# Layer norm, windowed attention with far-key term, and routed gated feed-forward

A Trainium2 kernel in Tile, and a series of changes to it. Each change is traced through the code, then its result is given.

The first phase normalises token tiles, projects 512-token units into q, k and v through DRAM tiles, and runs attention over head pairs; the index patterns fix `NT` = 8, `HS` = 4, `KC` = 4 and `PU` = 4. Generators (`norms`, `fill`, `routes`) are advanced a piece at a time between attention steps, and `later` defers a store until `tick()` has run a given number of turns. Scores are multiplied by a mask, so keys outside the window score zero, and the values of the far keys, whose tiles are not scored at all, enter through a sum formed with the `ones` matmul. The second phase gathers tokens by the table that `route` built, runs each expert's gated feed-forward and scatters rows back to `out`. Engines are ordered by dependencies the framework tracks on tiles, slots and DRAM tensors, so a store counts only once its callback has issued it.

## The inputs

The reference program's inputs, by name, type and shape:

~~~text
L0_attn_x: float32 [8, 1024, 512]
L0_attn_Wq: float32 [512, 512]
L0_attn_bq: float32 [512]
L0_attn_Wk: float32 [512, 512]
L0_attn_bk: float32 [512]
L0_attn_Wv: float32 [512, 512]
L0_attn_bv: float32 [512]
L0_ffn_w_router: float32 [512, 32]
L0_ffn_w_gate: float32 [32, 512, 512]
L0_ffn_w_up: float32 [32, 512, 512]
L0_ffn_w_down: float32 [32, 512, 512]
~~~

## The kernel

This version passes the check below.

~~~python
from contextlib import ExitStack
import concourse.bass as bass
import concourse.tile as tile
from concourse import mybir
from concourse.masks import make_identity
from concourse._compat import with_exitstack
F32 = mybir.dt.float32
F32R = mybir.dt.float32r
I32 = mybir.dt.int32
AF = mybir.ActivationFunctionType
ALU = mybir.AluOpType
AX = mybir.AxisListType
PSUM = bass.MemoryType.PSUM
DRAM = bass.MemoryType.DRAM
P = 128
D = 32
LN_EPS = 1e-5
FAR = float(1 << 22)
@with_exitstack
def kernel_body(
    ctx: ExitStack,
    tc: tile.TileContext,
    x: bass.AP,
    wqkv: list,
    bqk: bass.AP,
    bv: bass.AP,
    w_router: bass.AP,
    w_gate: bass.AP,
    w_up: bass.AP,
    w_down: bass.AP,
    out: bass.AP,
    B: int,
):
    nc = tc.nc
    T, E = x.shape
    S = T // B
    NE = w_router.shape[1]
    FF = w_gate.shape[2]
    NT = S // P
    KC = E // P
    FC = FF // P
    NCK = E // D
    TPB = P // NCK
    U = 512
    NU = T // U
    PU = U // P
    HS = NT // 2
    C = -(-5 * T // (4 * NE))
    QN = -(-C // P)
    QROWS = [min(P, C - q * P) for q in range(QN)]
    ROWS = P * NE * QN
    scale = D ** -0.5
    const = ctx.enter_context(tc.tile_pool(name="const", bufs=1))
    dram = ctx.enter_context(tc.tile_pool(name="dram", bufs=1, space=DRAM))
    xn_d = dram.tile([T, E], F32, name="xn_d")
    tab_d = dram.tile([ROWS, 2], I32, name="tab_d")
    ident = const.tile([P, P], F32, name="ident")
    make_identity(nc, ident)
    ones = const.tile([P, P], F32, name="ones")
    nc.gpsimd.memset(ones, 1.0)
    eps = const.tile([P, 1], F32, name="eps")
    nc.gpsimd.memset(eps, LN_EPS)
    mask = const.tile([P, 3 * P], F32, name="mask")
    nc.gpsimd.memset(mask, 1.0)
    nc.gpsimd.affine_select(
        out=mask[:, 0:P], in_=mask[:, 0:P], pattern=[[1, P]], compare_op=ALU.is_ge,
        fill=0.0, base=0, channel_multiplier=-1,
    )
    nc.gpsimd.affine_select(
        out=mask[:, 2 * P :], in_=mask[:, 2 * P :], pattern=[[-1, P]], compare_op=ALU.is_gt,
        fill=0.0, base=0, channel_multiplier=1,
    )
    tri = mask[:, 0:P]
    eid = const.tile([P, NE], F32, name="eid")
    nc.gpsimd.iota(
        eid, pattern=[[1, NE]], base=-NE, channel_multiplier=0, allow_small_or_imprecise_dtypes=True
    )
    pair = const.tile([P, B * NT, 2], I32, name="pair")
    pair_f = pair.bitcast(F32)
    nc.gpsimd.iota(pair[:, :, 0], pattern=[[P, B * NT]], base=0, channel_multiplier=1)
    row_i = const.tile([P, B * NT], I32, name="row_i")
    count = const.tile([P, NE], F32, name="count")
    nc.gpsimd.memset(count, 0.0)
    far_keys = const.tile([P, HS, 2, 2], F32, name="far_keys")
    nc.gpsimd.memset(far_keys, float(S - 3 * P))
    nc.gpsimd.memset(far_keys[:, 0, :, 0], float(S - 2 * P))
    nc.gpsimd.memset(far_keys[:, HS - 1, :, 1], float(S - 2 * P))
    tab_rows = tab_d.rearrange("(p r) c -> p r c", p=P)
    def load_raw(pool, w, name):
        t = pool.tile([P, KC, E], F32, tag="raw", name=f"raw_{name}")
        nc.sync.dma_start(out=t, in_=w.rearrange("(k p) f -> p k f", p=P))
        return t
    def split(pool, tag, name, raw):
        hi = pool.tile([P, KC, E], F32R, tag=f"{tag}h", name=f"{name}_h")
        lo = pool.tile([P, KC, E], F32R, tag=f"{tag}l", name=f"{name}_l")
        for h in range(2):
            ks = slice(h * KC // 2, (h + 1) * KC // 2)
            nc.scalar.copy(hi[:, ks], raw[:, ks])
            nc.vector.tensor_sub(lo[:, ks], raw[:, ks], hi[:, ks].bitcast(F32))
        return hi, lo
    with ExitStack() as ph:
        wp = ph.enter_context(tc.tile_pool(name="wqkv", bufs=1))
        xp = ph.enter_context(tc.tile_pool(name="xp", bufs=2))
        xtp = ph.enter_context(tc.tile_pool(name="xtp", bufs=1))
        stg = ph.enter_context(tc.tile_pool(name="stg", bufs=2))
        stk = ph.enter_context(tc.tile_pool(name="stk", bufs=2))
        vp = ph.enter_context(tc.tile_pool(name="vp", bufs=2))
        prob = ph.enter_context(tc.tile_pool(name="prob", bufs=2))
        ptp = ph.enter_context(tc.tile_pool(name="ptp", bufs=1))
        rout = ph.enter_context(tc.tile_pool(name="rout", bufs=1))
        small = ph.enter_context(tc.tile_pool(name="small", bufs=3))
        ps_s = ph.enter_context(tc.tile_pool(name="ps_s", bufs=3, space=PSUM))
        ps_t = ph.enter_context(tc.tile_pool(name="ps_t", bufs=2, space=PSUM))
        ps_o = ph.enter_context(tc.tile_pool(name="ps_o", bufs=1, space=PSUM))
        ps_m = ph.enter_context(tc.tile_pool(name="ps_m", bufs=2, space=PSUM))
        waiting = []
        turn = [0]
        def later(fn, turns):
            waiting.append((turn[0] + turns, fn))
        def tick():
            turn[0] += 1
            for item in [w for w in waiting if w[0] <= turn[0]]:
                waiting.remove(item)
                item[1]()
        mv_of = {}
        def load_x(b, t, name):
            xt = xp.tile([P, E], F32, tag="x", name=f"{name}_{b}_{t}", bufs=3)
            nc.sync.dma_start(out=xt, in_=x[b * S + t * P : b * S + (t + 1) * P, :])
            return xt
        def stats(b, tiles):
            if b not in mv_of:
                mv_of[b] = small.tile([P, NT, 2], F32, tag="mv", name=f"mv_{b}", bufs=2)
            xt = load_x(b, tiles[0], "xs")
            for t in tiles:
                nxt = load_x(b, t + 1, "xs") if t < tiles[-1] else None
                yield
                st = small.tile([P, 6], F32, tag="st", name=f"st_{b}_{t}")
                nc.vector.bn_stats(st, xt)
                nc.vector.bn_aggr(mv_of[b][:, t, :], st)
                xt = nxt
            ts = slice(tiles[0], tiles[-1] + 1)
            yield
            nc.scalar.activation(mv_of[b][:, ts, 1], mv_of[b][:, ts, 1], AF.Sqrt, bias=eps)
            yield
            nc.vector.reciprocal(mv_of[b][:, ts, 1], mv_of[b][:, ts, 1])
        def norm(b, tiles):
            mv = mv_of[b]
            xt = load_x(b, tiles[0], "xl")
            store = None
            for t in tiles:
                if store:
                    store()
                nxt = load_x(b, t + 1, "xl") if t < tiles[-1] else None
                yield
                xn = xp.tile([P, E], F32, tag="xn", name=f"xn_{b}_{t}")
                nc.vector.tensor_scalar(
                    xn, xt, mv[:, t, 0:1], mv[:, t, 1:2], ALU.subtract, ALU.mult
                )
                nc.gpsimd.tensor_add(xt, xt, xn)
                rows = slice(b * S + t * P, b * S + (t + 1) * P)
                def store(rows=rows, xn=xn, xt=xt):
                    nc.sync.dma_start(out=xn_d[rows, :], in_=xn)
                    nc.sync.dma_start(out=out[rows, :], in_=xt)
                xt = nxt
            yield
            store()
            normed[0] += len(tiles)
        normed = [0]
        def layer_norm(b, tiles):
            yield from stats(b, tiles)
            yield from norm(b, tiles)
        TR, MM = 109, 216
        def all_norms():
            for b in range(1, B):
                yield from layer_norm(b, range(NT))
        norms = all_norms()
        w_sb = []
        routes = []
        lg_of = {}
        qk_of, v_of = {}, {}
        xh = xtp.tile([P, KC, U], F32R, name="xh")
        xl = xtp.tile([P, KC, U], F32R, name="xl")
        xn_of = {}
        def load_xn(u, t):
            if u < NU:
                xn = xp.tile([P, E], F32, tag="xr", name=f"xr_{u}_{t}")
                nc.sync.dma_start(out=xn, in_=xn_d[u * U + t * P : u * U + (t + 1) * P, :])
                xn_of[u, t] = xn
        def transposes(u, t):
            if u < NU:
                xn = xn_of.pop((u, t))
                pt = ps_m.tile([P, KC, P], F32, tag="m", name=f"ptx_{u}_{t}")
                for k in range(KC):
                    nc.tensor.transpose(pt[:, k, :], xn[:, k * P : (k + 1) * P], ident)
                ts = slice(t * P, (t + 1) * P)
                nc.vector.tensor_copy(xh[:, :, ts], pt)
                nc.vector.tensor_sub(xl[:, :, ts], pt, xh[:, :, ts].bitcast(F32))
        def need(u):
            while normed[0] < (u + 1) * U // P and u < NU:
                next(norms, None)
        def project(u):
            b, n0 = u * U // S, u * U % S // P
            if u == 0:
                for t in range(PU):
                    load_xn(0, t)
                    yield 0
                    transposes(0, t)
                    yield 3 * MM
            if b not in lg_of:
                lg_of[b] = rout.tile([P, NT, NE], F32, tag="lg", name=f"lg_{b}", bufs=2)
            pl = ps_m.tile([2 * NE, U], F32, tag="m", name=f"pl_{u}")
            for k in range(KC):
                for j, r in enumerate((xh, xl)):
                    nc.tensor.matmul(
                        pl, wr_sb[:, k, :], r[:, k, :],
                        start=(k == 0 and j == 0), stop=(k == KC - 1 and j == 1),
                    )
                if k % 2:
                    yield 4 * MM
            lt = stg.tile([2 * NE, U], F32, tag="vs", name=f"lt_{u}", bufs=1)
            nc.scalar.copy(lt, pl)
            qk_of[u] = []
            for i in range(2):
                qk_d = dram.tile([2, E, U], F32, name=f"qk_{u}_{i}")
                qk_of[u].append(qk_d)
                wh, wl = w_sb[i]
                for cb in range(KC):
                    fs = slice(cb * P, (cb + 1) * P)
                    pm = ps_m.tile([P, U], F32, tag="m", name=f"pm_{u}_{i}_{cb}")
                    for k in range(KC):
                        for j, (l, r) in enumerate(((wh, xh), (wh, xl), (wl, xh))):
                            nc.tensor.matmul(
                                pm, l[:, k, fs], r[:, k, :],
                                start=(k == 0 and j == 0), stop=(k == KC - 1 and j == 2),
                            )
                        if k == KC - 1:
                            st = stg.tile([P, 2, U], F32R, tag="st", name=f"st_{u}_{i}_{cb}")
                            bias = bqk_sb[:, i, cb : cb + 1]
                            nc.vector.tensor_scalar_add(st[:, 0], pm, bias)
                            nc.vector.scalar_tensor_tensor(
                                st[:, 1], pm, bias, st[:, 0].bitcast(F32), ALU.add, ALU.subtract
                            )
                            later(lambda o=qk_d[:, fs, :].rearrange("h p t -> p h t"), s=st.bitcast(F32):
                                  nc.sync.dma_start(out=o, in_=s), 4)
                        yield 3 * MM
            pg = ps_m.tile([P, PU, 2, NE], F32, tag="m", name=f"pg_{u}")
            for t in range(PU):
                nc.tensor.transpose(
                    pg[:, t].rearrange("p h e -> p (h e)"), lt[:, t * P : (t + 1) * P],
                    ident[: 2 * NE, : 2 * NE],
                )
            lg = lg_of[b][:, n0 : n0 + PU, :]
            nc.scalar.copy(lg, pg[:, :, 1, :])
            nc.vector.tensor_tensor(lg, lg, pg[:, :, 0, :], ALU.add)
            yield 3 * MM
            need(u + 1)
            wh, wl = w_sb[2]
            v_d = dram.tile([U, E], F32, name=f"v_{u}")
            v_of[u] = v_d
            for t in range(PU):
                load_xn(u + 1, t)
                ts = slice(t * P, (t + 1) * P)
                pm = ps_m.tile([P, E], F32, tag="m", name=f"pv_{u}_{t}")
                for k in range(KC):
                    for j, (l, r) in enumerate(((xh, wh), (xh, wl), (xl, wh))):
                        nc.tensor.matmul(
                            pm, l[:, k, ts], r[:, k, :],
                            start=(k == 0 and j == 0), stop=(k == KC - 1 and j == 2),
                        )
                    if k == KC - 1:
                        vs = stg.tile([P, E], F32, tag="vs", name=f"vs_{u}_{t}", bufs=1)
                        nc.vector.tensor_tensor(vs, pm, bv_sb, ALU.add)
                        later(lambda o=v_d[ts, :], s=vs: nc.sync.dma_start(out=o, in_=s), 4)
                    yield 3 * MM
                transposes(u + 1, t)
                yield KC * TR + (6 * MM if t == PU - 1 else 0)
            if n0 + PU == NT:
                routes.append(route(b))
        def route(b):
            lg = lg_of.pop(b)
            def wide(v):
                return v.unsqueeze(2).to_broadcast([P, NT, NE])
            red = small.tile([P, NT], F32, tag="red", name=f"red_{b}", bufs=1)
            nc.vector.tensor_reduce(red, lg, AX.X, ALU.max)
            yield
            pr = rout.tile([P, NT, NE], F32, tag="pr", name=f"pr_{b}")
            nc.gpsimd.tensor_tensor(pr, lg, wide(red), ALU.subtract)
            yield
            nc.scalar.activation(pr, pr, AF.Exp)
            yield
            nc.vector.tensor_reduce(red, pr, AX.X, ALU.add)
            yield
            nc.vector.reciprocal(red, red)
            nc.gpsimd.tensor_tensor(pr, pr, wide(red), ALU.mult)
            yield
            gate = small.tile([P, NT], F32, tag="gate", name=f"gate_{b}", bufs=1)
            nc.vector.tensor_reduce(gate, pr, AX.X, ALU.max)
            cols = slice(b * NT, (b + 1) * NT)
            nc.gpsimd.tensor_copy(pair_f[:, cols, 1], gate)
            hot = rout.tile([P, NT, NE], F32, tag="hot", name=f"hot_{b}")
            eids = eid.unsqueeze(1).to_broadcast([P, NT, NE])
            yield
            nc.vector.tensor_tensor(hot, pr, wide(gate), ALU.is_equal)
            nc.gpsimd.tensor_tensor(hot, hot, eids, ALU.mult)
            yield
            top = small.tile([P, NT], F32, tag="top", name=f"top_{b}", bufs=1)
            nc.vector.tensor_reduce(top, hot, AX.X, ALU.min)
            yield
            nc.vector.tensor_tensor(hot, eids, wide(top), ALU.is_equal)
            yield
            before = rout.tile([P, NT, NE], F32, tag="before", name=f"before_{b}")
            nc.gpsimd.tensor_copy(before[:, 0, :], count)
            for t in range(1, NT):
                nc.gpsimd.tensor_add(before[:, t, :], before[:, t - 1, :], hot[:, t - 1, :])
            nc.gpsimd.tensor_add(count, before[:, NT - 1, :], hot[:, NT - 1, :])
            yield
            yield
            ps = ps_m.tile([P, NT, NE], F32, tag="m", name=f"pos_{b}")
            psf = ps.rearrange("p t e -> p (t e)")
            nc.tensor.matmul(psf, tri, hot.rearrange("p t e -> p (t e)"), start=True, stop=False)
            nc.tensor.matmul(psf, ones, before.rearrange("p t e -> p (t e)"), start=False, stop=True)
            nc.vector.tensor_tensor(hot, hot, ps, ALU.mult)
            yield
            pos = small.tile([P, NT], F32, tag="pos", name=f"pos_{b}", bufs=1)
            nc.vector.tensor_reduce(pos, hot, AX.X, ALU.add)
            yield
            nq = NE * QN
            row = small.tile([P, NT], F32, tag="row", name=f"row_{b}", bufs=1)
            add = small.tile([P, QN + 1, NT], F32, tag="add", name=f"add_{b}", bufs=1)
            for q in range(1, QN):
                nc.vector.tensor_scalar(
                    add[:, q], pos, q * P + 0.5, float(1 - P * nq), ALU.is_gt, ALU.mult
                )
            nc.vector.tensor_scalar(add[:, QN], pos, C + 0.5, FAR, ALU.is_gt, ALU.mult)
            nc.vector.tensor_scalar_mul(add[:, 0], pos, float(nq))
            nc.vector.tensor_scalar_mul(row, top, float(QN))
            yield
            for q in range(QN + 1):
                nc.gpsimd.tensor_add(row, row, add[:, q])
            nc.gpsimd.tensor_copy(row_i[:, cols], row)
            for t in range(b * NT, (b + 1) * NT):
                yield
                nc.gpsimd.indirect_dma_start(
                    out=tab_d[:, :],
                    out_offset=bass.IndirectOffsetOnAxis(ap=row_i[:, t : t + 1], axis=0),
                    in_=pair[:, t, :],
                    in_offset=None,
                    bounds_check=ROWS - 1,
                    oob_is_err=False,
                )
        class Pair:
            pass
        def g_of(s, g):
            h, t = g // 2, g % 2 * HS + s
            return h, t, max(t - 1, 0), min(t + 2, NT)
        def fetch(n):
            u, t = n // PU, n % PU
            pr = Pair()
            pr.n = n
            pr.raw = []
            for i, parts in enumerate(((0, 0, 1), (0, 1, 0))):
                raw = stk.tile([3 * D, NCK, P], F32, tag="raw", name=f"raw_{n}_{i}")
                src = qk_of[u][i][:, :, t * P : (t + 1) * P].rearrange("h (c d) t -> h d c t", d=D)
                for s, part in enumerate(parts):
                    nc.sync.dma_start(out=raw[s * D : (s + 1) * D], in_=src[part])
                pr.raw.append(raw)
            pr.v = vp.tile([P, 2 * NT, D], F32, tag="v", name=f"v_{n}", bufs=3)
            nc.sync.dma_start(
                out=pr.v,
                in_=v_of[u][t * P : (t + 1) * P, :].rearrange(
                    "(hb ti) (c d) -> (ti c) hb d", ti=TPB, d=D
                ),
            )
            return pr
        def relay(pr, piece):
            i, h = piece % 2, piece // 2
            if h == 0:
                o = stk.tile([3 * D, 2 * NT, P], F32R, tag=f"qk{i}", name=f"qk_{pr.n}_{i}")
                pr.qk.append(o)
            src = pr.raw[i].rearrange("p c (hb ti) -> p hb ti c", ti=TPB)
            dst = pr.qk[i].rearrange("p hb (ti c) -> p hb ti c", ti=TPB)
            hs = slice(h * NT, (h + 1) * NT)
            nc.vector.tensor_copy(dst[:, hs], src[:, hs])
        def far_values(pr):
            v4 = pr.v.rearrange("p (h t) d -> p t h d", h=2)
            rest = vp.tile([P, HS, 2, 2, D], F32, tag="rest", name=f"rest_{pr.n}", bufs=1)
            def r(t):
                return rest[:, t % HS, :, t // HS, :]
            add = nc.gpsimd.tensor_add
            nc.gpsimd.tensor_copy(r(NT - 3), v4[:, NT - 1])
            for t in range(NT - 4, -1, -1):
                add(r(t), r(t + 1), v4[:, t + 2])
            nc.gpsimd.tensor_copy(r(NT - 2), v4[:, 0])
            for t in range(2, NT - 2):
                add(r(t), r(t), r(NT - 2))
                add(r(NT - 2), r(NT - 2), v4[:, t - 1])
            add(r(NT - 1), r(NT - 2), v4[:, NT - 3])
            pr.rest = rest
        def far_sums(pr):
            ps = ps_m.tile([P, HS * 4 * D], F32, tag="m", name=f"psr_{pr.n}")
            nc.tensor.matmul(
                ps, ones, pr.rest.rearrange("p s h f d -> p (s h f d)"), start=True, stop=True
            )
            pr.rs = vp.tile([P, HS * 4, D], F32, tag="rs", name=f"rs_{pr.n}")
            nc.scalar.copy(pr.rs, ps.rearrange("p (a d) -> p a d", d=D))
        W3 = 3 * P
        def scores(pr, s, g):
            h, t, j0, j1 = g_of(s, g)
            w = (j1 - j0) * P
            if g == 0:
                pr.p[s] = prob.tile([P, 4, W3], F32, tag="p", name=f"p_{pr.n}_{s}", bufs=3)
                pr.mx[s] = small.tile([P, 4], F32, tag="mx", name=f"mx_{pr.n}_{s}")
            ps = ps_s.tile([P, W3], F32, tag="s", name=f"s_{pr.n}_{s}_{g}")
            nc.tensor.matmul(
                ps[:, :w], pr.qk[0][:, h * NT + t, :], pr.qk[1][:, h * NT + j0 : h * NT + j1, :],
                start=True, stop=True,
            )
            m0 = (j0 - t + 1) * P
            nc.vector.tensor_tensor_reduce(
                pr.p[s][:, g, W3 - w : W3], ps[:, :w], mask[:, m0 : m0 + w],
                scale=scale, scalar=0.0, op0=ALU.mult, op1=ALU.max,
                accum_out=pr.mx[s][:, g : g + 1],
            )
            if g == 3:
                nc.vector.tensor_scalar_mul(pr.nm[:, s * 4 : s * 4 + 4], pr.mx[s], -1.0)
        def exps(pr, s, g):
            _, _, j0, j1 = g_of(s, g)
            w = (j1 - j0) * P
            pg = pr.p[s][:, g, W3 - w : W3]
            c = slice(s * 4 + g, s * 4 + g + 1)
            nc.scalar.activation(pg, pg, AF.Exp, bias=pr.nm[:, c], accum_out=pr.den[:, c])
        PTN = [2, 3, 3, 2, 1]
        def roles(s):
            yield -1, (s - 1 if s else HS), (2 if s > 1 else s), (range(4) if s else (1, 3))
            yield 0, s, (0, 1, 1, 1)[s], range(4)
            yield 1, s + 1, 0, (range(4) if s < HS - 1 else (0, 2))
        last_filled = [NU * PU]
        def transposed(pr, s, r):
            dj, k, place, gs = list(roles(s))[r]
            if pr.pT is None:
                pr.pT = [
                    ptp.tile([P, 4, n * P], F32, tag=f"pT{i}", name=f"pT_{pr.n}_{i}")
                    for i, n in enumerate(PTN)
                ]
            pt = ps_t.tile([P, 4, P], F32, tag="t", name=f"t_{pr.n}_{s}_{r}")
            for g in gs:
                _, t, j0, j1 = g_of(s, g)
                c = W3 - (j1 - t - dj) * P
                nc.tensor.transpose(pt[:, g, :], pr.p[s][:, g, c : c + P], ident)
            g0, gd = gs[0], gs[1] - gs[0]
            o = pr.pT[k][:, g0::gd, place * P : (place + 1) * P]
            copy = nc.vector.tensor_copy if r == 1 and pr.n >= last_filled[0] else nc.scalar.copy
            copy(o, pt[:, g0::gd, :])
        def values(pr, k):
            if pr.o is None:
                pr.o = ps_o.tile([P, HS * P], F32, tag="o", name=f"o_{pr.n}")
            n = PTN[k]
            for g in range(4):
                h, half = g // 2, g % 2
                j = k + half * HS if k < HS else HS - half
                q0 = max(k - 1, 0) if k < HS else (HS - 1) * (1 - half)
                nc.tensor.matmul(
                    pr.o[g * D : (g + 1) * D, q0 * P : (q0 + n) * P],
                    pr.v[:, h * NT + j, :], pr.pT[k][:, g, :],
                    start=(k == 0), stop=(k == HS), skip_group_check=True,
                    tile_position=(0, g * D),
                )
        def finish_a(pr):
            pr.oT = vp.tile([P, HS * P], F32, tag="oT", name=f"oT_{pr.n}", bufs=1)
            nc.scalar.copy(pr.oT, pr.o)
            nc.scalar.activation(pr.em, pr.nm, AF.Exp)
            den = pr.den
            ef = small.tile([P, HS * 4], F32, tag="ef", name=f"ef_{pr.n}")
            nc.gpsimd.tensor_tensor(ef, pr.em, far_keys.rearrange("p s h f -> p (s h f)"), ALU.mult)
            nc.gpsimd.tensor_add(den, den, ef)
            wide = [P, HS * 4, D]
            nc.gpsimd.tensor_tensor(pr.rs, pr.rs, pr.em.unsqueeze(2).to_broadcast(wide), ALU.mult)
        def finish_b(pr):
            pr.rd = small.tile([P, HS * 4], F32, tag="rd", name=f"rd_{pr.n}")
            nc.vector.reciprocal(pr.rd, pr.den)
            ps = ps_m.tile([P, HS * 4, D], F32, tag="m", name=f"av_{pr.n}")
            for s in range(HS):
                nc.tensor.transpose(
                    ps[:, s * 4 : s * 4 + 4, :].rearrange("p g d -> p (g d)"),
                    pr.oT[:, s * P : (s + 1) * P], ident,
                )
            wide = [P, HS * 4, D]
            nc.vector.tensor_tensor(pr.rs, ps, pr.rs, ALU.add)
            nc.gpsimd.tensor_tensor(pr.rs, pr.rs, pr.rd.unsqueeze(2).to_broadcast(wide), ALU.mult)
            o = pr.rs.rearrange("p (a f) d -> p a f d", f=2)
            bs = pr.base.rearrange("p (f s) (h d) -> p f (s h) d", f=2, d=D)
            for f in range(2):
                nc.gpsimd.tensor_add(bs[:, f], bs[:, f], o[:, :, f, :])
            later(lambda o=pr.rows, s=pr.base: nc.sync.dma_start(out=o, in_=s), 12)
        def load_base(pr):
            n = pr.n
            b, hp = n // NT, n % NT
            pr.rows = out[b * S : (b + 1) * S, hp * 2 * D : (hp + 1) * 2 * D].rearrange(
                "(t p) d -> p t d", p=P
            )
            pr.base = vp.tile([P, NT, 2 * D], F32, tag="base", name=f"base_{n}", bufs=2)
            nc.sync.dma_start(out=pr.base, in_=pr.rows)
        first = layer_norm(0, range(PU))
        for _ in range(PU):
            next(first)
        raws = []
        for i, w in enumerate(wqkv[:2]):
            raws.append(load_raw(stk, w, i))
        for _ in first:
            tick()
        for _ in range(3):
            tick()
        bqk_sb = const.tile([P, 2, KC], F32, name="bqk_sb")
        nc.sync.dma_start(out=bqk_sb, in_=bqk)
        bv_sb = const.tile([P, E], F32, name="bv_sb")
        nc.sync.dma_start(out=bv_sb, in_=bv.unsqueeze(0).to_broadcast([P, E]))
        wr_raw = rout.tile([P, KC, NE], F32, tag="pr", name="wr_raw")
        nc.sync.dma_start(out=wr_raw, in_=w_router.rearrange("(k p) e -> p k e", p=P))
        tab = stg.tile([P, NE * QN, 2], I32, tag="vs", name="tab", bufs=1)
        nc.gpsimd.memset(tab, 0)
        nc.gpsimd.iota(tab[:, :, 0], pattern=[[1, NE * QN]], base=T, channel_multiplier=NE * QN)
        nc.sync.dma_start(out=tab_rows, in_=tab)
        for i in range(2):
            w_sb.append(split(wp, f"w{i}", f"w{i}", raws[i]))
        w_sb.append(split(wp, "w2", "w2", load_raw(stk, wqkv[2], 2)))
        wr_sb = const.tile([P, KC, 2 * NE], F32R, name="wr_sb")
        nc.vector.tensor_copy(wr_sb[:, :, :NE], wr_raw)
        nc.vector.tensor_sub(wr_sb[:, :, NE:], wr_raw, wr_sb[:, :, :NE].bitcast(F32))
        rest_ln = layer_norm(0, range(PU, NT))
        for _ in project(0):
            tick()
            next(rest_ln, None)
        for _ in rest_ln:
            tick()
        for _ in range(4):
            tick()
        NPR = NU * PU
        steps = [(n, s) for n in range(NPR) for s in range(HS)]
        pairs = {}
        done = [0]
        def projects():
            for u in range(1, NU):
                yield from project(u)
                done[0] = u
        fill = projects()
        unit_cost = PU * KC * TR + 6 * MM + (KC * (2 * KC + PU) + 2 + KC) * 3 * MM
        left = [unit_cost * (NU - 1)]
        credit = [0.0]
        def filled():
            ns = next(fill, None)
            tick()
            if ns is None:
                credit[0] = 0.0
                if last_filled[0] == NPR:
                    last_filled[0] = max(pairs) + 1
                return False
            credit[0] -= ns
            left[0] -= ns
            return True
        def pace(i):
            tick()
            u = done[0] + 1
            this = max(left[0] - unit_cost * (NU - 1 - u), 0.0)
            steps_u = max(HS * PU * u - 7 - i, 1)
            steps_all = max(HS * PU * (NU - 1) - 7 - i, 1)
            credit[0] += max(left[0] / steps_all, this / steps_u) / 4
            while credit[0] > 0 and filled():
                pass
        def begin(n):
            if n < NPR:
                while done[0] < n // PU:
                    filled()
                    if done[0] == n // PU:
                        for _ in range(4):
                            tick()
                pr = pairs[n] = fetch(n)
                pr.p, pr.mx = {}, {}
                pr.pT = pr.o = None
                pr.qk = []
                pr.den = small.tile([P, HS * 4], F32, tag="den", name=f"den_{n}")
                pr.nm = small.tile([P, HS * 4], F32, tag="nm", name=f"nm_{n}")
                pr.em = small.tile([P, HS * 4], F32, tag="em", name=f"em_{n}")
        def relays(n, pieces):
            if n < NPR:
                for i in pieces:
                    relay(pairs[n], i)
        def at(i):
            return pairs[steps[i][0]], steps[i][1]
        def scores_at(i, gs):
            if i < len(steps):
                for g in gs:
                    scores(*at(i), g)
        def exps_at(i, gs):
            if i < len(steps):
                for g in gs:
                    exps(*at(i), g)
        ordered = ctx.enter_context(ExitStack())
        ordered.enter_context(tc.manual_schedule())
        last = len(steps) - 1
        def values_at(i):
            for lag, sv, ks in ((1, 3, (2, 4)), (2, 3, (3,)), (1, 1, (0,)), (1, 2, (1,))):
                if 0 <= i - lag <= last and steps[i - lag][1] == sv:
                    pv, _ = at(i - lag)
                    for k in ks:
                        values(pv, k)
                    if ks == (3,):
                        finish_a(pv)
        begin(0)
        relays(0, range(4))
        begin(1)
        relays(1, range(1))
        for i in range(2):
            scores_at(i, range(4))
        exps_at(0, range(4))
        for i in range(len(steps) + 5):
            n, s = steps[min(i, last)]
            live = i <= last
            if live:
                pr, _ = at(i)
                if s == 0:
                    far_values(pr)
                if s == 2:
                    begin(n + 2)
                    load_base(pr)
                    relays(n + 1, (3,))
                scores_at(i + 2, (0,))
                pace(i)
                exps_at(i + 1, (0,))
            values_at(i)
            if not live:
                tick()
            if live:
                transposed(pr, s, 0)
                exps_at(i + 1, (1,))
                scores_at(i + 2, (1,))
                if s == 3:
                    far_sums(pr)
                pace(i)
                if s == 3:
                    relays(n + 2, (0,))
                if s < 2:
                    relays(n + 1, (1 + s,))
                transposed(pr, s, 1)
                exps_at(i + 1, (2,))
                scores_at(i + 2, (2,))
                pace(i)
                for _ in range(4 if i < 6 else i * 6 % 7 < 6):
                    next(norms, None)
                transposed(pr, s, 2)
                exps_at(i + 1, (3,))
                scores_at(i + 2, (3,))
                pace(i)
                if routes and next(routes[0], 0) == 0:
                    routes.pop(0)
            if 0 <= i - 3 <= last and steps[i - 3][1] == HS - 1:
                finish_b(pairs.pop(steps[i - 3][0]))
        for r in routes:
            for _ in r:
                tick()
        while waiting:
            tick()
        ordered.close()
    with ExitStack() as ph:
        wsp = ph.enter_context(tc.tile_pool(name="wsp", bufs=2))
        gat = ph.enter_context(tc.tile_pool(name="gat", bufs=2))
        act = ph.enter_context(tc.tile_pool(name="act", bufs=2))
        ps_x = ph.enter_context(tc.tile_pool(name="ps_x", bufs=2, space=PSUM))
        ps_h = ph.enter_context(tc.tile_pool(name="ps_h", bufs=2, space=PSUM))
        ps_y = ph.enter_context(tc.tile_pool(name="ps_y", bufs=2, space=PSUM))
        slots = act.tile([P, NE * QN, 2], I32, tag="slots", name="slots", bufs=1)
        nc.sync.dma_start(out=slots, in_=tab_rows)
        gates = slots.bitcast(F32)
        near = act.tile([P, NE * QN], I32, tag="near", name="near", bufs=1)
        nc.vector.tensor_scalar_min(near, slots[:, :, 0], float(T - 1))
        def gather(e):
            tiles = []
            for name, src in (("xg", xn_d), ("bs", out)):
                t = gat.tile([P, QN, E], F32, tag=name, name=f"{name}_{e}")
                for q, n in enumerate(QROWS):
                    s = e * QN + q
                    nc.gpsimd.indirect_dma_start(
                        out=t[:n, q, :],
                        out_offset=None,
                        in_=src[:, :],
                        in_offset=bass.IndirectOffsetOnAxis(ap=near[:n, s : s + 1], axis=0),
                        bounds_check=T - 1,
                        oob_is_err=False,
                    )
                tiles.append(t)
            return tiles
        def inputs(e, xg):
            xh = act.tile([P, KC, C], F32R, tag="xh", name=f"exh_{e}")
            xl = act.tile([P, KC, C], F32R, tag="xl", name=f"exl_{e}")
            for k in range(KC):
                pt = ps_x.tile([P, C], F32, tag="x", name=f"px_{e}_{k}")
                for q, n in enumerate(QROWS):
                    nc.tensor.transpose(
                        pt[:, q * P : q * P + n], xg[:n, q, k * P : (k + 1) * P], ident[:n, :n]
                    )
                nc.scalar.copy(xh[:, k, :], pt)
                nc.vector.tensor_sub(xl[:, k, :], pt, xh[:, k, :].bitcast(F32))
            return xh, xl
        srcs = [(e, i) for e in range(NE) for i in range(3)]
        ws = (w_gate, w_up, w_down)
        raw_of, w_of = {}, {}
        def load_w(m):
            if m < len(srcs):
                e, i = srcs[m]
                raw_of[m] = load_raw(wsp, ws[i][e], f"e{e}_{i}")
        def split_w(m):
            if m < len(srcs):
                e, i = srcs[m]
                w_of[m] = split(wsp, f"ew{i}", f"ew{e}_{i}", raw_of.pop(m))
        got = {0: gather(0)}
        for m in range(3):
            load_w(m)
            split_w(m)
        load_w(3)
        load_w(4)
        xT = {0: inputs(0, got[0][0])}
        got[1] = gather(1)
        for e in range(NE):
            xh, xl = xT.pop(e)
            bs = got.pop(e)[1]
            wg, wu, wd = (w_of.pop(e * 3 + i) for i in range(3))
            hh = act.tile([P, FC, C], F32R, tag="hh", name=f"hh_{e}")
            hl = act.tile([P, FC, C], F32R, tag="hl", name=f"hl_{e}")
            for f in range(FC):
                fs = slice(f * P, (f + 1) * P)
                pgu = []
                for name, (wh, wl) in (("g", wg), ("u", wu)):
                    ps = ps_h.tile([P, C], F32, tag=name, name=f"p{name}_{e}_{f}")
                    for k in range(KC):
                        for j, (l, r) in enumerate(((wh, xh), (wh, xl), (wl, xh))):
                            nc.tensor.matmul(
                                ps, l[:, k, fs], r[:, k, :],
                                start=(k == 0 and j == 0), stop=(k == KC - 1 and j == 2),
                            )
                    pgu.append(ps)
                sg = act.tile([P, C], F32, tag="sg", name=f"sg_{e}_{f}")
                nc.scalar.activation(sg, pgu[0], AF.Silu)
                nc.vector.tensor_tensor(sg, pgu[1], sg, ALU.mult)
                nc.scalar.copy(hh[:, f, :], sg)
                nc.vector.tensor_sub(hl[:, f, :], sg, hh[:, f, :].bitcast(F32))
                if f < 3:
                    m = e * 3 + 3 + f
                    split_w(m)
                    load_w(m + 2)
            if e + 1 < NE:
                xT[e + 1] = inputs(e + 1, got[e + 1][0])
            for q, n in enumerate(QROWS):
                s = e * QN + q
                py = ps_y.tile([P, E], F32, tag="y", name=f"py_{e}_{q}")
                for f in range(FC):
                    for j, (l, r) in enumerate(((hh, wd[0]), (hh, wd[1]), (hl, wd[0]))):
                        nc.tensor.matmul(
                            py[:n, :], l[:, f, q * P : q * P + n], r[:, f, :],
                            start=(f == 0 and j == 0), stop=(f == FC - 1 and j == 2),
                        )
                yo = act.tile([P, E], F32, tag="yo", name=f"yo_{e}_{q}", bufs=QN)
                nc.vector.scalar_tensor_tensor(
                    yo[:n, :], py[:n, :], gates[:n, s, 1:2], bs[:n, q, :], ALU.mult, ALU.add
                )
                nc.gpsimd.indirect_dma_start(
                    out=out[:, :],
                    out_offset=bass.IndirectOffsetOnAxis(ap=slots[:n, s, 0:1], axis=0),
                    in_=yo[:n, :],
                    in_offset=None,
                    bounds_check=T - 1,
                    oob_is_err=False,
                )
            if e + 2 < NE:
                got[e + 2] = gather(e + 2)
def kernel(**inputs):
    import numpy as np
    import concourse.bacc as bacc
    from concourse.bass_utils import run_bass_kernel_spmd
    def given(name):
        return np.asarray(inputs["L0_" + name])
    def by_chunk(v):
        return v.reshape(-1, P).T
    x = given("attn_x")
    B, S, E = x.shape
    arrays = {
        "x": x.reshape(B * S, E),
        "wq": given("attn_Wq").T,
        "wk": given("attn_Wk").T,
        "wv": given("attn_Wv").T,
        "bqk": np.stack([by_chunk(given(f"attn_b{n}")) for n in "qk"], axis=1),
        "bv": given("attn_bv"),
        "w_router": given("ffn_w_router"),
        "w_gate": given("ffn_w_gate"),
        "w_up": given("ffn_w_up"),
        "w_down": given("ffn_w_down"),
    }
    arrays = {f"in_{n}_dram": np.ascontiguousarray(a) for n, a in arrays.items()}
    nc = bacc.Bacc("TRN2", target_bir_lowering=False, num_devices=1)
    args = [
        nc.dram_tensor(n, a.shape, mybir.dt.from_np(a.dtype), kind="ExternalInput").ap()
        for n, a in arrays.items()
    ]
    out = nc.dram_tensor("out_0_dram", (B * S, E), F32, kind="ExternalOutput").ap()
    with tile.TileContext(nc) as tc:
        kernel_body(
            tc, args[0], args[1:4], *args[4:], out, B
        )
    r = run_bass_kernel_spmd(nc, [arrays], core_ids=[0])
    return r.results[0]["out_0_dram"].reshape(B, S, E)
~~~

## The check

Each version is built for the chip and then run in the instruction-level simulator with its race detector on. The run must end, and the outputs must be finite and agree with the reference within bounds. A version can fail by a data race (a PSUM bank conflict among them), a semaphore race, a deadlock, NaN or inf, wrong values, a read of memory that it has not written, or a refusal by the build. The simulator fills memory that was never written with NaN and refuses most reads of bytes that still belong to an earlier tile. Tile gives a tile its slot at its first write; tiles of one tag take their slots in the order in which the code first writes them, while other ready work may be reordered; a deadlock over slots is found when the kernel is built.

## Change 1, to the kernel above

~~~diff
--- before.py
+++ after.py
@@ -85,6 +85,9 @@
     nc.gpsimd.memset(far_keys, float(S - 3 * P))
     nc.gpsimd.memset(far_keys[:, 0, :, 0], float(S - 2 * P))
     nc.gpsimd.memset(far_keys[:, HS - 1, :, 1], float(S - 2 * P))
+    tab = const.tile([P, NE * QN, 2], I32, name="tab")
+    nc.gpsimd.memset(tab, 0)
+    nc.gpsimd.iota(tab[:, :, 0], pattern=[[1, NE * QN]], base=T, channel_multiplier=NE * QN)
     tab_rows = tab_d.rearrange("(p r) c -> p r c", p=P)
     def load_raw(pool, w, name):
         t = pool.tile([P, KC, E], F32, tag="raw", name=f"raw_{name}")
@@ -124,7 +127,7 @@
                 item[1]()
         mv_of = {}
         def load_x(b, t, name):
-            xt = xp.tile([P, E], F32, tag="x", name=f"{name}_{b}_{t}", bufs=3)
+            xt = xp.tile([P, E], F32, tag="x", name=f"{name}_{b}_{t}")
             nc.sync.dma_start(out=xt, in_=x[b * S + t * P : b * S + (t + 1) * P, :])
             return xt
         def stats(b, tiles):
@@ -241,7 +244,7 @@
                                 st[:, 1], pm, bias, st[:, 0].bitcast(F32), ALU.add, ALU.subtract
                             )
                             later(lambda o=qk_d[:, fs, :].rearrange("h p t -> p h t"), s=st.bitcast(F32):
-                                  nc.sync.dma_start(out=o, in_=s), 4)
+                                  nc.sync.dma_start(out=o, in_=s), 2)
                         yield 3 * MM
             pg = ps_m.tile([P, PU, 2, NE], F32, tag="m", name=f"pg_{u}")
             for t in range(PU):
@@ -270,17 +273,17 @@
                     if k == KC - 1:
                         vs = stg.tile([P, E], F32, tag="vs", name=f"vs_{u}_{t}", bufs=1)
                         nc.vector.tensor_tensor(vs, pm, bv_sb, ALU.add)
-                        later(lambda o=v_d[ts, :], s=vs: nc.sync.dma_start(out=o, in_=s), 4)
+                        later(lambda o=v_d[ts, :], s=vs: nc.sync.dma_start(out=o, in_=s), 2)
                     yield 3 * MM
                 transposes(u + 1, t)
-                yield KC * TR + (6 * MM if t == PU - 1 else 0)
+                yield KC * TR
             if n0 + PU == NT:
                 routes.append(route(b))
         def route(b):
             lg = lg_of.pop(b)
             def wide(v):
                 return v.unsqueeze(2).to_broadcast([P, NT, NE])
-            red = small.tile([P, NT], F32, tag="red", name=f"red_{b}", bufs=1)
+            red = small.tile([P, NT], F32, tag="red", name=f"red_{b}")
             nc.vector.tensor_reduce(red, lg, AX.X, ALU.max)
             yield
             pr = rout.tile([P, NT, NE], F32, tag="pr", name=f"pr_{b}")
@@ -293,7 +296,7 @@
             nc.vector.reciprocal(red, red)
             nc.gpsimd.tensor_tensor(pr, pr, wide(red), ALU.mult)
             yield
-            gate = small.tile([P, NT], F32, tag="gate", name=f"gate_{b}", bufs=1)
+            gate = small.tile([P, NT], F32, tag="gate", name=f"gate_{b}")
             nc.vector.tensor_reduce(gate, pr, AX.X, ALU.max)
             cols = slice(b * NT, (b + 1) * NT)
             nc.gpsimd.tensor_copy(pair_f[:, cols, 1], gate)
@@ -303,7 +306,7 @@
             nc.vector.tensor_tensor(hot, pr, wide(gate), ALU.is_equal)
             nc.gpsimd.tensor_tensor(hot, hot, eids, ALU.mult)
             yield
-            top = small.tile([P, NT], F32, tag="top", name=f"top_{b}", bufs=1)
+            top = small.tile([P, NT], F32, tag="top", name=f"top_{b}")
             nc.vector.tensor_reduce(top, hot, AX.X, ALU.min)
             yield
             nc.vector.tensor_tensor(hot, eids, wide(top), ALU.is_equal)
@@ -321,12 +324,12 @@
             nc.tensor.matmul(psf, ones, before.rearrange("p t e -> p (t e)"), start=False, stop=True)
             nc.vector.tensor_tensor(hot, hot, ps, ALU.mult)
             yield
-            pos = small.tile([P, NT], F32, tag="pos", name=f"pos_{b}", bufs=1)
+            pos = small.tile([P, NT], F32, tag="pos", name=f"pos_{b}")
             nc.vector.tensor_reduce(pos, hot, AX.X, ALU.add)
             yield
             nq = NE * QN
-            row = small.tile([P, NT], F32, tag="row", name=f"row_{b}", bufs=1)
-            add = small.tile([P, QN + 1, NT], F32, tag="add", name=f"add_{b}", bufs=1)
+            row = small.tile([P, NT], F32, tag="row", name=f"row_{b}")
+            add = small.tile([P, QN + 1, NT], F32, tag="add", name=f"add_{b}")
             for q in range(1, QN):
                 nc.vector.tensor_scalar(
                     add[:, q], pos, q * P + 0.5, float(1 - P * nq), ALU.is_gt, ALU.mult
@@ -491,7 +494,7 @@
             bs = pr.base.rearrange("p (f s) (h d) -> p f (s h) d", f=2, d=D)
             for f in range(2):
                 nc.gpsimd.tensor_add(bs[:, f], bs[:, f], o[:, :, f, :])
-            later(lambda o=pr.rows, s=pr.base: nc.sync.dma_start(out=o, in_=s), 12)
+            later(lambda o=pr.rows, s=pr.base: nc.sync.dma_start(out=o, in_=s), 6)
         def load_base(pr):
             n = pr.n
             b, hp = n // NT, n % NT
@@ -644,7 +647,7 @@
                 exps_at(i + 1, (2,))
                 scores_at(i + 2, (2,))
                 pace(i)
-                for _ in range(4 if i < 6 else i * 6 % 7 < 6):
+                for _ in range(4 if i < 6 else i * 3 % 4 < 3):
                     next(norms, None)
                 transposed(pr, s, 2)
                 exps_at(i + 1, (3,))
@@ -657,7 +660,7 @@
         for r in routes:
             for _ in r:
                 tick()
-        while waiting:
+        for _ in range(8):
             tick()
         ordered.close()
     with ExitStack() as ph:
~~~

The change adds a `const` tile `tab` beside the `stg` one, gives `x` tiles two slots, shortens three `later` delays, gives route temporaries three slots, adjusts yield costs and `norms` pacing, and replaces the final `waiting` drain with eight ticks. Two things are to be checked: whether every callback in `waiting` runs before `ordered.close()`, and whether each `x` slot's last reader is issued before its next load.

`tick()` runs a callback once its turn is reached. The last `finish_b` is called at `i = last + 3`, after that step's own `tick()`, and asks for 6 turns. Steps `last + 4` and `last + 5` tick once each and `for _ in range(8)` adds eight, which makes 10. The `qk_d` and `v_d` stores ask for 2 turns, and `begin(NPR - 4)` completes the last unit by step `last - 21`, with four `pace` ticks in every step from there. `waiting` is empty at `ordered.close()`.

`stats` and `norm` have at most two `x` tiles in use at once. In `stats`, loading tile t + 1 takes the slot of t - 1, whose `bn_stats` stands one iteration earlier. In `norm`, the last reader is the `out` store inside `store()`, called just ahead of `load_x`.

Only one such generator is live at a time. `first` is exhausted before `rest_ln` exists, and the 11 yields of `rest_ln` run out within the 43 that `project(0)` makes before `need(1)` can advance `norms`. Two slots suffice.

Verdict: it passes the check.

Result: the version passed the check.

## Change 2, on top of change 1

~~~diff
--- before.py
+++ after.py
@@ -519,9 +519,6 @@
         nc.sync.dma_start(out=bv_sb, in_=bv.unsqueeze(0).to_broadcast([P, E]))
         wr_raw = rout.tile([P, KC, NE], F32, tag="pr", name="wr_raw")
         nc.sync.dma_start(out=wr_raw, in_=w_router.rearrange("(k p) e -> p k e", p=P))
-        tab = stg.tile([P, NE * QN, 2], I32, tag="vs", name="tab", bufs=1)
-        nc.gpsimd.memset(tab, 0)
-        nc.gpsimd.iota(tab[:, :, 0], pattern=[[1, NE * QN]], base=T, channel_multiplier=NE * QN)
         nc.sync.dma_start(out=tab_rows, in_=tab)
         for i in range(2):
             w_sb.append(split(wp, f"w{i}", f"w{i}", raws[i]))
@@ -546,7 +543,7 @@
                 yield from project(u)
                 done[0] = u
         fill = projects()
-        unit_cost = PU * KC * TR + 6 * MM + (KC * (2 * KC + PU) + 2 + KC) * 3 * MM
+        unit_cost = PU * KC * TR + (KC * (2 * KC + PU) + 2 + KC) * 3 * MM
         left = [unit_cost * (NU - 1)]
         credit = [0.0]
         def filled():
~~~

The change removes the `stg` tile `tab`, so that the DMA into `tab_rows` reads the `const` tile of that name, and drops `6 * MM` from `unit_cost`. Two things are to be checked: whether the `const` tile `tab` is fully written before the DMA into `tab_rows` reads it, and whether each unit's `qk_of` and `v_of` stores are issued before `fetch` reads them.

`nc.gpsimd.memset(tab, 0)` writes all of the `const` tile `[P, NE * QN, 2]`, and the `iota` then overwrites column 0. Both stand near the top of `kernel_body`, ahead of `nc.sync.dma_start(out=tab_rows, in_=tab)`, and the name `tab` is bound nowhere else now. The DMA therefore depends on both writes. No other tile shares this tag in `const`, so the slot is never reused. The table's initial rows are complete.

The last `st` of a unit is followed by the yield after `k == KC - 1` and the yield after the `lg` addition. Each yield is followed by at least one `tick()`, so its 2-turn store is issued before the v projection. The last `vs` is followed by its own yield and by `yield KC * TR`; the second tick issues that store before the generator resumes and `done[0] = u` runs. `begin` calls `fetch` only after `while done[0] < n // PU` ends, and unit 0 is driven to its end with a tick per yield. `unit_cost` changes only how often `pace` calls `filled()`, so every store precedes its read.

Verdict: it passes the check.

Result: the version passed the check.

## Change 3, on top of change 2

~~~diff
--- before.py
+++ after.py
@@ -271,19 +271,19 @@
                             start=(k == 0 and j == 0), stop=(k == KC - 1 and j == 2),
                         )
                     if k == KC - 1:
-                        vs = stg.tile([P, E], F32, tag="vs", name=f"vs_{u}_{t}", bufs=1)
+                        vs = stg.tile([P, E], F32, tag="st", name=f"vs_{u}_{t}")
                         nc.vector.tensor_tensor(vs, pm, bv_sb, ALU.add)
-                        later(lambda o=v_d[ts, :], s=vs: nc.sync.dma_start(out=o, in_=s), 2)
+                        later(lambda o=v_d[ts, :], s=vs: nc.sync.dma_start(out=o, in_=s), 10)
                     yield 3 * MM
                 transposes(u + 1, t)
-                yield KC * TR
+                yield KC * TR + (6 * MM if t == PU - 1 else 0)
             if n0 + PU == NT:
                 routes.append(route(b))
         def route(b):
             lg = lg_of.pop(b)
             def wide(v):
                 return v.unsqueeze(2).to_broadcast([P, NT, NE])
-            red = small.tile([P, NT], F32, tag="red", name=f"red_{b}")
+            red = small.tile([P, NT], F32, tag="red", name=f"red_{b}", bufs=1)
             nc.vector.tensor_reduce(red, lg, AX.X, ALU.max)
             yield
             pr = rout.tile([P, NT, NE], F32, tag="pr", name=f"pr_{b}")
@@ -296,7 +296,7 @@
             nc.vector.reciprocal(red, red)
             nc.gpsimd.tensor_tensor(pr, pr, wide(red), ALU.mult)
             yield
-            gate = small.tile([P, NT], F32, tag="gate", name=f"gate_{b}")
+            gate = small.tile([P, NT], F32, tag="gate", name=f"gate_{b}", bufs=1)
             nc.vector.tensor_reduce(gate, pr, AX.X, ALU.max)
             cols = slice(b * NT, (b + 1) * NT)
             nc.gpsimd.tensor_copy(pair_f[:, cols, 1], gate)
~~~

The change moves `vs` to tag `st`, delays its store to ten turns, adds `6 * MM` to each unit's last yield, and gives `red` and `gate` one slot each. Two things are to be checked: whether each `vs` store is issued before a later `st`-tagged tile is written into its slot, and whether the `v_d` rows each `fetch` reads have their stores issued first.

Tag `st` has two slots, so a tile can reuse the slot of the tile two before it once that tile's store is done. Successive `vs` writes are 5 yields apart: the one after `k == KC - 1`, the one after `transposes`, and three within the next `k` loop. Each yield brings at least one `tick()`, so at least 10 ticks separate `vs_t` from `vs_{t+2}`, and the tenth issues the store before the generator resumes to write. After the third and fourth `vs`, the first two `st` tiles of the next unit come 12 and 11 yields later. The `qk` stores wait only 2 turns. No slot is rewritten ahead of its store.

Of `v_d`, `fetch(n)` reads only the rows of `vs` number `n % PU`. When `done[0] = u` is set, the first `vs` is at least 17 ticks old and the second at least 12, so both are stored. The third and fourth are read 8 and 12 steps after the first pair's `fetch`, at four `pace` ticks a step. For unit 0, four extra ticks precede `begin(0)`, and `begin(3)` comes at step 6.

`routes[0]` alone advances until exhausted, so single slots for `red` and `gate` never overlap.

Verdict: it passes the check.

Result: the version passed the check.

## Change 4, on top of change 1

~~~diff
--- before.py
+++ after.py
@@ -494,7 +494,7 @@
             bs = pr.base.rearrange("p (f s) (h d) -> p f (s h) d", f=2, d=D)
             for f in range(2):
                 nc.gpsimd.tensor_add(bs[:, f], bs[:, f], o[:, :, f, :])
-            later(lambda o=pr.rows, s=pr.base: nc.sync.dma_start(out=o, in_=s), 6)
+            later(lambda o=pr.rows, s=pr.base: nc.sync.dma_start(out=o, in_=s), 12)
         def load_base(pr):
             n = pr.n
             b, hp = n // NT, n % NT
@@ -546,7 +546,7 @@
                 yield from project(u)
                 done[0] = u
         fill = projects()
-        unit_cost = PU * KC * TR + 6 * MM + (KC * (2 * KC + PU) + 2 + KC) * 3 * MM
+        unit_cost = PU * KC * TR + (KC * (2 * KC + PU) + 2 + KC) * 3 * MM
         left = [unit_cost * (NU - 1)]
         credit = [0.0]
         def filled():
~~~

The change delays the store of `pr.base` from six turns to twelve and drops `6 * MM` from `unit_cost`. Two things are to be checked: whether each `pr.base` store is issued before `load_base` refills its slot two pairs later, and whether the store that the last `finish_b` hands to `later` comes due within the ticks that remain before `ordered.close()`.

`finish_b` for pair n runs at the end of step 4n + 6, and `load_base` for pair n + 2 at step 4n + 10, ahead of that step's first `pace`. The three steps between call `pace` four times each, giving at least 12 ticks; the twelfth issues the store. The slot is free in time, so this place holds.

The last `finish_b` runs at `i = last + 3`, after that step's `tick()`. Steps `last + 4` and `last + 5` give 2 ticks. The loop over `routes` gives none: `begin(NPR - 4)` forces the last unit complete by step `last - 21`, the earlier route is already exhausted, and the 22 steps from there make 22 calls of `next(routes[0], 0)`. `route` yields 22 times, so at most its final `indirect_dma_start` remains, without a yield. `for _ in range(8)` gives 8.

That is 10 turns against 12. The callback is still in `waiting` at `ordered.close()` and nothing runs it afterwards. Columns 448 to 511 of the last batch in `out` never receive their attention term, and the expert phase gathers them as they are.

Verdict: it gives wrong values.

Result: the version gave wrong values.

~~~text
output 0 (8, 1024, 512): relative error 2.908e-02 (under 2e-2 is asked for); farthest at (7, 149, 498): -0.95639967918396 for 2.746349573135376
~~~

## Change 5, on top of change 2

~~~diff
--- before.py
+++ after.py
@@ -273,10 +273,10 @@
                     if k == KC - 1:
                         vs = stg.tile([P, E], F32, tag="vs", name=f"vs_{u}_{t}", bufs=1)
                         nc.vector.tensor_tensor(vs, pm, bv_sb, ALU.add)
-                        later(lambda o=v_d[ts, :], s=vs: nc.sync.dma_start(out=o, in_=s), 2)
+                        later(lambda o=v_d[ts, :], s=vs: nc.sync.dma_start(out=o, in_=s), 4)
                     yield 3 * MM
                 transposes(u + 1, t)
-                yield KC * TR
+                yield KC * TR + (6 * MM if t == PU - 1 else 0)
             if n0 + PU == NT:
                 routes.append(route(b))
         def route(b):
@@ -306,7 +306,7 @@
             nc.vector.tensor_tensor(hot, pr, wide(gate), ALU.is_equal)
             nc.gpsimd.tensor_tensor(hot, hot, eids, ALU.mult)
             yield
-            top = small.tile([P, NT], F32, tag="top", name=f"top_{b}")
+            top = small.tile([P, NT], F32, tag="top", name=f"top_{b}", bufs=1)
             nc.vector.tensor_reduce(top, hot, AX.X, ALU.min)
             yield
             nc.vector.tensor_tensor(hot, eids, wide(top), ALU.is_equal)
~~~

The change delays the `vs` store from two turns to four, adds `6 * MM` to each unit's last yield, and gives `top` one slot. Two things are to be checked: whether each `vs` store is issued before the next `vs` or `lt` is written into the single slot of tag `vs`, and whether every read of `top` in one `route` precedes the next route's write.

Tag `vs` has one slot, shared by `lt` and the four `vs` tiles of a unit. From one `vs` write to the next there are 5 yields: after `k == KC - 1`, after `transposes`, and after the next `k` = 0, 1 and 2. Each is followed by a `tick()`, so the 4-turn store is issued at the fourth, one yield ahead of the next write. After the last `vs` come its own yield, the `transposes` yield, and the next unit's two yields at `k` = 1 and `k` = 3 of the `pl` loop. The fourth tick issues the store, and only then does the generator resume to `nc.scalar.copy(lt, pl)`. The transposes that read `lt` stand ahead of the first `vs`. The added `6 * MM` alters `credit`, not the tick count per yield. When unit u ends, at most its fourth `vs` still waits for its store, and the `fetch` that reads those rows, for pair 4u + 3, stands 12 steps after the one for pair 4u; for unit 0 the four ticks ahead of `begin(0)` issue it.

`top` is written by one `tensor_reduce` and read by the `is_equal` comparison with `wide(top)` and by `nc.vector.tensor_scalar_mul(row, top, float(QN))`. Only `routes[0]` is advanced, and it is popped when exhausted; the final loop also drains routes in order. Both reads in one batch therefore precede the next batch's write.

Verdict: it passes the check.

Result: the version passed the check.
